# A change to a kernel

A Trainium2 kernel in Tile. Each change is traced through the code before it is run; then its result is given, and at the end why.

## The inputs

From the reference program:

~~~python
kernel_name = 'mk_gnn_resnorm_d2_gnn_r8_4ca959'
~~~

The reference program's inputs, by name, type and shape:

~~~text
x: float32 [1250, 512]
src: int32 [40000]
dst: int32 [40000]
edge_attr_64: float32 [40000, 64]
L0_gnn_ln1_g: float32 [512]
L0_gnn_ln1_b: float32 [512]
L0_gnn_Wl: float32 [512, 512]
L0_gnn_Wr: float32 [512, 512]
L0_gnn_att: float32 [8, 64]
L0_gnn_gat_bias: float32 [512]
L0_gnn_ln2_g: float32 [512]
L0_gnn_ln2_b: float32 [512]
L0_gnn_W1: float32 [512, 2048]
L0_gnn_b1: float32 [2048]
L0_gnn_W2: float32 [2048, 512]
L0_gnn_b2: float32 [512]
L1_gnn_W_e: float32 [64, 512]
L1_gnn_b_e: float32 [512]
L1_gnn_W1: float32 [512, 1024]
L1_gnn_b1: float32 [1024]
L1_gnn_g1: float32 [1024]
L1_gnn_beta1: float32 [1024]
L1_gnn_W2: float32 [1024, 512]
L1_gnn_b2: float32 [512]
L1_gnn_g2: float32 [512]
L1_gnn_beta2: float32 [512]
L1_gnn_eps: float32 []
~~~

## The kernel

This version passes the check below. Parts that the changes do not touch are left out, as marked.

~~~python
from contextlib import ExitStack
import concourse.bass as bass
import concourse.tile as tile
from concourse import mybir
from concourse._compat import with_exitstack
F32 = mybir.dt.float32
BF16 = mybir.dt.bfloat16
I32 = mybir.dt.int32
AF = mybir.ActivationFunctionType
OP = mybir.AluOpType
AX = mybir.AxisListType
PSUM = bass.MemoryType.PSUM
DRAM = bass.MemoryType.DRAM
P = 128
N = 1250
D = 512
HEADS = 8
CH = D // HEADS
# ... lines 19 to 21 left out
KD = D // P
NB = 10
PN = [128] * 9 + [98]
EP, ET = 125, 320
# ... lines 26 to 31 left out
TW = D + 2 * HEADS
BIG = 1e30
LN_EPS = 1e-5
NCH = [(0, 512), (512, 512), (1024, 226)]
@with_exitstack
def general_path(ctx, tc, x, src, dst, edge_attr, ln1_g, ln1_b, Wl, Wr, att, gat_bias,
# ... lines 38 to 65 left out
    const = ctx.enter_context(tc.tile_pool(name="const", bufs=1))
# ... lines 67 to 69 left out
    def row(ap, n, name, pool=const):
# ... lines 71 to 75 left out
    ident = const.tile([P, P], F32, name="ident")
    nc.vector.tensor_scalar(ident, jp, 0.0, None, op0=OP.is_equal)
# ... lines 78 to 87 left out
    ln_eps = const.tile([P, 1], F32, name="ln_eps")
# ... lines 89 to 93 left out
    first = const.tile([P, 3], F32, name="first")
# ... lines 95 to 102 left out
    cols = const.tile([P, 52], F32, name="cols")
    with tc.tile_pool(name="colsp", bufs=1) as cp, tc.tile_pool(name="colsq", bufs=1, space=PSUM) as cq:
        rows = cp.tile([52, P], F32, name="rows")
        at = 0
# ... lines 107 to 109 left out
        pt = cq.tile([P, 52], F32, name="pt")
# ... lines 111 to 119 left out
        nc.scalar.activation(rs, var, AF.Sqrt, bias=ln_eps)
        nc.vector.reciprocal(rs, rs)
    with tc.tile_pool(name="fillp", bufs=1) as fp:
# ... lines 123 to 134 left out
    with ExitStack() as s1:
        wp = s1.enter_context(tc.tile_pool(name="wp", bufs=1))
        np_ = s1.enter_context(tc.tile_pool(name="np", bufs=2))
        nq = s1.enter_context(tc.tile_pool(name="nq", bufs=1, space=PSUM))
# ... lines 139 to 143 left out
        sp = s1.enter_context(tc.tile_pool(name="sp", bufs=1))
        sw = s1.enter_context(tc.tile_pool(name="sw", bufs=1))
        sq = s1.enter_context(tc.tile_pool(name="sq", bufs=2, space=PSUM))
# ... lines 147 to 181 left out
        for t0 in range(0, ET, TG):
# ... lines 183 to 188 left out
            for t1 in range(t0, t0 + TG, 4):
                pr = sq.tile([EP, 4, P], F32, name="pr")
# ... lines 191 to 194 left out
                    same = sw.tile([EP, EP], BF16, name="same")
# ... lines 196 to 219 left out
        rs = np_.tile([P, NB], F32, name="rs", bufs=1)
        inverse_std(rs, mv[:, :, 1])
        for b in range(NB):
# ... lines 223 to 228 left out
            pt = nq.tile([P, KD, P], F32, name="pt1")
            for k in range(KD):
                nc.tensor.transpose(pt[:, k, :pn], h[:pn, k * P:(k + 1) * P], ident[:pn, :pn])
            hT = np_.tile([P, KD, P], F32, name="hT")
            nc.scalar.copy(hT[:, :, :pn], pt[:, :, :pn])
            for w, table in ((wl, xl_t), (wr, xr_t)):
                pm = nq.tile([P, D], F32, name="pm")
# ... lines 236 to 245 left out
    G = 8
    rec_read = None
    att_puts = []
    with ExitStack() as s2:
        ip = s2.enter_context(tc.tile_pool(name="ip", bufs=2))
        ep = s2.enter_context(tc.tile_pool(name="ep", bufs=2))
        eq = s2.enter_context(tc.tile_pool(name="eq", bufs=2, space=PSUM))
# ... lines 253 to 274 left out
        def same_dst(pool, psum, t0, n):
# ... lines 276 to 278 left out
            S = pool.tile([P, 4, P], F32, name="S")
# ... lines 280 to 282 left out
        for g0 in range(0, NT, G):
# ... lines 284 to 287 left out
            for q0 in range(0, g, 4):
# ... lines 289 to 294 left out
                xv = xr[:, :n, :]
# ... lines 296 to 318 left out
            pm = eq.tile([P, G * HEADS], F32, name="pm2", tag="ptr")
# ... lines 320 to 324 left out
            for q0 in range(0, g, 4):
                n = min(4, g - q0)
                t0 = g0 + q0
                S = same_dst(ep, eq, t0, n)
                xv = xl[:, q0:q0 + n, :].rearrange("p t (h c) -> p (t h) c", c=CH)
# ... lines 330 to 333 left out
                for j in range(n):
                    ps = eq.tile([P, D], F32, name="pnum", bufs=3)
# ... lines 336 to 359 left out
    with ExitStack() as s3:
        mp = s3.enter_context(tc.tile_pool(name="mp", bufs=1))
        mw = s3.enter_context(tc.tile_pool(name="mw", bufs=3))
        mq = s3.enter_context(tc.tile_pool(name="mq", bufs=2, space=PSUM))
        part = mp.tile([P, 3, TW + 1], F32, name="part")
# ... lines 365 to 454 left out
    with ExitStack() as s3:
        mp = s3.enter_context(tc.tile_pool(name="mp2", bufs=1))
        mw = s3.enter_context(tc.tile_pool(name="mw2", bufs=3))
        hp = s3.enter_context(tc.tile_pool(name="hp", bufs=2))
        hq = s3.enter_context(tc.tile_pool(name="hq", bufs=2, space=PSUM))
        rs = mp.tile([P, NB], F32, name="rs3")
# ... lines 461 to 463 left out
        for n0, nn in NCH:
            hT = hp.tile([P, KD, 512], F32, name="hT3", bufs=1)
# ... lines 466 to 484 left out
            for b in blocks:
                pn = PN[b]
                o = b * P - n0
                py = hq.tile([P, D], F32, name="py")
# ... lines 489 to 491 left out
                xv = x_sb[:pn, b, :]
# ... lines 493 to 498 left out
        for b in range(NB):
            pn = PN[b]
            xv = x_sb[:pn, b, :]
# ... lines 502 to 506 left out
    vp = ctx.enter_context(tc.tile_pool(name="vp", bufs=1))
# ... lines 508 to 512 left out
    with ExitStack() as s4:
        fp = s4.enter_context(tc.tile_pool(name="fp", bufs=3))
        fq = s4.enter_context(tc.tile_pool(name="fq", bufs=2, space=PSUM))
# ... lines 516 to 518 left out
        for t0 in range(0, NT, 4):
# ... lines 520 to 532 left out
            S = same_dst(fp, fq, t0, n)
# ... lines 534 to 540 left out
            for j in range(n):
                ps = fq.tile([P, D], F32, name="ps5")
# ... lines 543 to 551 left out
    with ExitStack() as s5:
        lp = s5.enter_context(tc.tile_pool(name="lp", bufs=1))
        lw = s5.enter_context(tc.tile_pool(name="lw", bufs=3))
        lq = s5.enter_context(tc.tile_pool(name="lq", bufs=2, space=PSUM))
        own = owners(lp)
        part = lp.tile([P, 3, D], F32, name="part5")
        for c, m in TC:
            nc.sync.dma_start(part[:m, c, :], aggc_t[c * P:c * P + m, :])
        hT = lp.tile([P, KD, N], F32, name="hT5")
# ... lines 561 to 603 left out
        for b in range(NB):
# ... lines 605 to 608 left out
            xv = x_sb[:pn, b, :]
            nc.vector.tensor_add(xv, xv, pt[:pn])
            row_stats(lw, mv, b, xv)
        rs = lp.tile([P, NB], F32, name="rs6")
# ... lines 613 to 619 left out
KB = [44, 40, 37, 35, 33, 32, 31, 29, 27, 25]
KO = [sum(KB[:b]) for b in range(NB)]
# ... lines 622 to 625 left out
CX = CH + 1
LEFT, RIGHT = 20, 44
MID = RIGHT - LEFT
XW = HEADS * CX
CN, GB = 5, 7
GN = 20
ORDER = range(NB - 1, -1, -1)
NEG = 1e38
# ... lines 634 to 638 left out
def gnn_kernel(ctx, tc, x, src, dst, edge_attr, ln1_g, ln1_b, Wl, Wr, att, gat_bias,
# ... lines 640 to 647 left out
    def scatter(table, idx, rows, bound, group):
        s = nc.gpsimd.indirect_dma_start(
            out=table, out_offset=bass.IndirectOffsetOnAxis(ap=idx, axis=0),
            in_=rows, in_offset=None, bounds_check=bound, oob_is_err=False)
        tc.declare_no_dep(s.ins, group=group, reason="rows are unique")
        tc.add_to_no_dep_group(group, s.ins)
        return s
    def gather(rows, table, idx):
        return nc.gpsimd.indirect_dma_start(
            out=rows, out_offset=None, in_=table,
# ... lines 658 to 662 left out
    const = ctx.enter_context(tc.tile_pool(name="const", bufs=1))
    def row(ap, n, name, pool=const):
        t = pool.tile([P, n], F32, name=name)
        nc.sync.dma_start(t, bass.AP(tensor=ap.tensor, offset=ap.offset, ap=[[0, P], [1, n]]))
        return t
    jp = const.tile([P, P], I32, name="jp")
    nc.gpsimd.iota(jp, pattern=[[1, P]], base=0, channel_multiplier=-1)
# ... lines 670 to 677 stand in the diff
            def __getattr__(self, name):
                def call(*args, **kw):
                    ins = getattr(engine, name)(*args, **kw)
                    if latest:
                        tc.add_manual_dep(ins.ins, latest["ins"].ins.name, no_sync, reason="order of the program")
# ... lines 683 to 692 left out
    cols = const.tile([P, 72], F32, name="cols")
# ... lines 694 to 696 left out
    order = const.tile([P, KD, P], F32, name="order")
    wr = const.tile([P, KD, D], F32, name="wr")
    nxr9 = const.tile([P, HEADS, CX], F32, name="nxr9")
    ncols = const.tile([P, 2 * KD], F32, name="ncols")
    src_v = src.rearrange("(e o) -> e o", o=1)
    def to_src(engine, s_f, s_n, b):
        ks = slice(KO[b], KO[b] + KB[b])
# ... lines 704 to 706 left out
    with ExitStack() as s0:
        kl = s0.enter_context(tc.tile_pool(name="kl", bufs=1))
        hT = kl.tile([P, KD, N], F32, name="hT")
        wl = kl.tile([P, KD, D], F32, name="wl")
        hn = kl.tile([P, NB, D], F32, name="hn")
        q_b = kl.tile([P, D], F32, name="q_b")
        so = kl.tile([P, NB, 4], F32, name="so")
        bad = kl.tile([P, 3], F32, name="bad")
        s_n = kl.tile([P, KB[NB - 1]], I32, name="s_n")
        s_f = kl.tile([P, KB[NB - 1]], F32, name="s_f")
        xn = kl.tile([P, D], F32, name="xn")
        xT = kl.tile([P, KD, P], F32, name="xT")
        rT = kl.tile([P, KD, P], F32, name="rT")
        ones = kl.tile([P, P], F32, name="ones")
        xs = [kl.tile([P, HEADS, CX], F32, name=f"xo{b}") for b in range(NB)]
        t = kl.tile([P, HEADS, CH], F32, name="t")
        kp = s0.enter_context(tc.tile_pool(name="kp", bufs=1))
        kq = s0.enter_context(tc.tile_pool(name="kq", bufs=1, space=PSUM))
        lq = s0.enter_context(tc.tile_pool(name="lq", bufs=2, space=PSUM))
        V, A, T = (inorder(e) for e in (nc.vector, nc.scalar, nc.tensor))
# ... lines 727 to 736 left out
        rows = kp.tile([72, P], F32, name="rows")
        at = 0
# ... lines 739 to 753 left out
        V.tensor_scalar(ident, jp, 0.0, None, op0=OP.is_equal)
        V.memset(ones, 1.0)
        V.memset(ln_eps, LN_EPS)
        same = kp.tile([P, 2, P], F32, name="same")
# ... lines 758 to 774 left out
        held = kp.tile([P, 1], F32, name="held")
        V.tensor_scalar(held, free, -1.0, 1.0, op0=OP.mult, op1=OP.add)
        past = kp.tile([P, 1], F32, name="past")
        V.tensor_scalar(past, free, float(KB[0]), None, op0=OP.mult)
# ... lines 779 to 781 left out
        V.tensor_scalar(f_d, ident[:EP, :EP], f_f, None, op0=OP.mult)
        pa = kq.tile([P, KD], F32, name="pa", tag="pka")
        T.transpose(pa, att_r, ident[:KD, :KD])
# ... lines 785 to 789 left out
        V.tensor_scalar(pos, ac, 0.0, None, op0=OP.is_gt)
# ... lines 791 to 799 left out
        line = kp.tile([P, NB], I32, name="line")
# ... lines 801 to 807 left out
        V.tensor_scalar(back_, back_, low_, None, op0=OP.add)
# ... lines 809 to 811 left out
        V.tensor_scalar(flip, rk, float(RIGHT), -2.0, op0=OP.is_ge, op1=OP.mult)
        V.tensor_scalar(sg, pos, 2.0, -1.0, op0=OP.mult, op1=OP.add)
        V.scalar_tensor_tensor(q, flip, 1.0, sg, op0=OP.add, op1=OP.mult)
        V.scalar_tensor_tensor(val, ac, 0.8, q, op0=OP.mult, op1=OP.mult)
        V.tensor_mul(ac, ac, sg)
# ... lines 817 to 823 stand in the diff
        ordering(0, val)
        rs = kp.tile([P, 2, NB], F32, name="rs")
        w_t = kp.tile([P, KD, D], F32, name="w_t")
        def stats(*blocks):
            for b in blocks:
# ... lines 829 to 831 left out
        def root(b0, b1_):
            A.activation(rs[:, 0, b0:b1_], mv[:, b0:b1_, 1], AF.Sqrt, bias=ln_eps)
        def spread(b0, b1_):
            V.reciprocal(rs[:, 0, b0:b1_], rs[:, 0, b0:b1_])
            V.scalar_tensor_tensor(rs[:, 1, b0:b1_], mv[:, b0:b1_, 0], -1.0, rs[:, 0, b0:b1_], op0=OP.mult, op1=OP.mult)
        def normed(engine, *blocks):
            for b in blocks:
                pn = PN[b]
                if engine is V:
                    V.tensor_scalar(hn[:pn, b, :], x_sb[:pn, b, :], mv[:pn, b, 0:1], rs[:pn, 0, b:b + 1],
                                    op0=OP.subtract, op1=OP.mult)
                else:
                    A.activation(hn[:pn, b, :], x_sb[:pn, b, :], AF.Identity,
                                 scale=rs[:pn, 0, b:b + 1], bias=rs[:pn, 1, b:b + 1])
                nc.sync.dma_start(hn_t[b * P:b * P + pn, :], hn[:pn, b, :])
        def turned(n0, nn):
            for k in range(KD):
                pt = lq.tile([P, 512], F32, name="pt1")
                for b in range(n0 // P, (n0 + nn + P - 1) // P):
                    pn = PN[b]
                    T.transpose(pt[:, b * P - n0:b * P - n0 + pn], hn[:pn, b, k * P:(k + 1) * P], ident[:pn, :pn])
                A.activation(hT[:, k, n0:n0 + nn], pt[:, :nn], AF.Identity,
                             scale=cols[:, 52 + k:53 + k], bias=cols[:, 56 + k:57 + k])
        pms = {}
        def product(b):
            pms[b] = pm = lq.tile([P, D], F32, name="pm")
            for k in range(KD):
                T.matmul(pm[:PN[b]], hT[:, k, b * P:b * P + PN[b]], wl[:, k, :], start=(k == 0), stop=(k == KD - 1))
        def taken(b):
            A.copy(xs[b][:PN[b], :, 1:], pms.pop(b)[:PN[b]].rearrange("p (h c) -> p h c", c=CH))
        def lin(*blocks):
            for b in blocks:
                o, pn = xs[b], PN[b]
                V.scalar_tensor_tensor(t[:pn], o[:pn, :, 1:], 0.25, q_b[:pn].rearrange("p (h c) -> p h c", c=CH),
                                       op0=OP.mult, op1=OP.mult)
                V.tensor_reduce(o[:pn, :, 0:1], t[:pn], axis=AX.X, op=OP.add)
                nc.sync.dma_start(xl_t[b * P:b * P + pn, :], o[:pn].rearrange("p h c -> p (h c)"))
# ... lines 869 to 873 left out
            pt = lq.tile([P, KD, P], F32, name="pt1")
# ... lines 875 to 878 left out
        for r in range(KD):
            pm = lq.tile([P, KD, P], F32, name="pm")
# ... lines 881 to 886 left out
        V.scalar_tensor_tensor(t4, all_, float(LEFT), t4, op0=OP.is_lt, op1=OP.add)
        V.scalar_tensor_tensor(t4, all_, float(RIGHT), t4, op0=OP.is_gt, op1=OP.add)
        V.scalar_tensor_tensor(t4, ac, 1e12, t4, op0=OP.is_gt, op1=OP.add)
# ... lines 890 to 894 left out
        pt = kq.tile([P, 72], F32, name="pt", tag="s")
# ... lines 896 to 938 left out
        V.tensor_tensor(d_f, d_i, d2_i, op=OP.is_gt)
# ... lines 940 to 998 left out
        first = kp.tile([P, NB], F32, name="first")
        V.tensor_scalar(first, kb, -1.0, float(E), op0=OP.mult, op1=OP.add)
        zero = kp.tile([1, HEADS, CX], F32, name="zero")
# ... lines 1002 to 1004 left out
        lin(4, 5)
        full = kp.tile([P, NB], F32, name="full")
        sl = so[:, NB - 1, :]
        V.scalar_tensor_tensor(sl[:, 0:1], sl[:, 0:1], held, past, op0=OP.mult, op1=OP.add)
        V.tensor_add(sl[:, 0:1], sl[:, 0:1], sv[:, 0:1])
        V.tensor_tensor(first, first, so[:, :, 0], op=OP.min)
        V.tensor_copy(w_i, first)
        gather(s_n, src_v, w_i[:, NB - 1:NB])
        V.tensor_copy(v_i, so[:, :, 2])
        V.scalar_tensor_tensor(sl[:, 2:3], sl[:, 2:3], held, sv[:, 2:3], op0=OP.mult, op1=OP.add)
        V.tensor_scalar(v_c, so[:, :, 2], float(N - 1), None, op0=OP.min)
        gather(xn, hn_t, v_c[:, NB - 1:NB])
# ... lines 1017 to 1021 left out
        product(7)
        taken(7)
        lin(6)
        skip = kp.tile([P, NB], F32, name="skip")
        V.tensor_sub(skip, so[:, :, 0], first)
        sh = kp.tile([P, NB, KB[0]], F32, name="sh")
        in_ = kp.tile([P, NB, KB[0]], F32, name="in_")
        shape = [P, NB, KB[0]]
        V.tensor_tensor(sh, kk[:, None, :].to_broadcast(shape), skip[:, :, None].to_broadcast(shape), op=OP.subtract)
        V.tensor_tensor(in_, sh, so[:, :, 1:2].to_broadcast(shape), op=OP.is_lt)
        V.scalar_tensor_tensor(ok, sh, 0.0, in_, op0=OP.is_ge, op1=OP.mult)
        lin(7)
        product(8)
        pb = kq.tile([1, 3], F32, name="pb", tag="s")
        T.matmul(pb, ones[:, 0:1], bad, start=True, stop=True)
        to_src(V, s_f, s_n, NB - 1)
        bad1 = kp.tile([1, 1], F32, name="bad1")
# ... lines 1039 to 1044 stand in the diff
        A.copy(sgn, q_b.rearrange("p (h c) -> p h c", c=CH)[:, :, LEFT:RIGHT])
        A.copy(undo, pu_)
        pg = kq.tile([P, KD], F32, name="pg", tag="s")
# ... lines 1048 to 1073 stand in the diff
            fdram = sa.enter_context(tc.tile_pool(name="fdram", bufs=1, space=DRAM))
            xb_t = fdram.tile([N + 1, D], F32, name="xb_t")
            xo_t = fdram.tile([NP, D], F32, name="xo_t")
            eps1 = row(eps, 1, "eps1", fast)
            nc.vector.tensor_scalar(eps1, eps1, 1.0, None, op0=OP.add)
            back = fast.tile([P, P], F32, name="back")
            nc.vector.tensor_scalar(back, jp, float(-V0), None, op0=OP.is_equal)
            lone = fast.tile([P, 1], F32, name="lone")
            nc.vector.tensor_scalar(lone, jp[:, 0:1], float(-VN), -0.1 * BIG, op0=OP.is_le, op1=OP.mult)
            s2 = sa.enter_context(ExitStack())
            early = {}
# ... lines 1085 to 1090 stand in the diff
        ap = s1.enter_context(tc.tile_pool(name="ap", bufs=1))
        sp = s1.enter_context(tc.tile_pool(name="sp", bufs=3))
        bp = s1.enter_context(tc.tile_pool(name="bp", bufs=1))
        aq = s1.enter_context(tc.tile_pool(name="aq", bufs=1, space=PSUM))
        V, A, T, G = (inorder(e) for e in (nc.vector, nc.scalar, nc.tensor, nc.gpsimd))
        def get(rows, table, idx):
            return G.indirect_dma_start(out=rows, out_offset=None, in_=table,
                                        in_offset=bass.IndirectOffsetOnAxis(ap=idx, axis=0))
        def heads(t):
            return t.rearrange("p (h c) -> p h c", c=CH)
        none = bp.tile([1, D], F32, name="none", tag="t")
        V.memset(none, -NEG)
        nc.sync.dma_start(xb_t[N:N + 1, :], none)
        low = ap.tile([P, HEADS], F32, name="low")
        V.memset(low, -0.1 * BIG)
        be_b = row(b_e, D, "be_b", ap)
        b2_1 = ap.tile([1, D], F32, name="b2_1")
# ... lines 1108 to 1113 stand in the diff
            for k in range(KD):
                after(nc.sync.dma_start(w1[:, k, :], W1[k * P:(k + 1) * P, :]), [ins], "behind the first gathers")
            for f in range(0, FF // P, 4):
                after(nc.sync.dma_start(w2[:, f:f + 4, :], W2[f * P:(f + 4) * P, :].rearrange("(f p) d -> p f d", p=P)),
                      [ins], "behind the first gathers")
        def normed_of(b):
            blk = dict(b=b, xn=bp.tile([P, D], F32, name="xn"))
            get(blk["xn"], hn_t, v_c[:, b:b + 1])
            return blk
        def slots_of(b):
# ... lines 1124 to 1126 left out
            for _ in range(3):
                yield
            to_src(V, s_f[:, 0:KB[b]], s_n[:, 0:KB[b]], b)
        def rows_of(blk):
            blk["xx"] = bp.tile([P, D], F32, name="xx", bufs=3)
            get(blk["xx"], x, v_c[:, blk["b"]:blk["b"] + 1])
        def place():
            yield "late"
            while held["ps"] == 2:
                yield
                yield "late"
            held["ps"] += 1
        def xr_of(blk):
            yield from place()
            pt = aq.tile([P, KD, P], F32, name="pt1", tag="pu", bufs=4)
            for k in range(KD):
                T.transpose(pt[:, k, :], blk["xn"][:, k * P:(k + 1) * P], ident)
            yield
            xT = bp.tile([P, KD, P], F32, name="xT", tag="t")
            for k in range(KD):
                A.activation(xT[:, k, :], pt[:, k, :], AF.Identity,
                             scale=ncols[:, k:k + 1], bias=ncols[:, KD + k:KD + k + 1])
            held["ps"] -= 1
            yield from place()
            pm = aq.tile([P, D], F32, name="pm", tag="pu", bufs=4)
# ... lines 1152 to 1158 stand in the diff
        def wr_order():
            w_t = w1[:, 0, :].rearrange("p (k d) -> p k d", k=KD)
            yield "late"
            pts = []
            for k in range(KD):
                pts.append(aq.tile([P, KD, P], F32, name="pt1", tag="pu", bufs=4))
                for r in range(KD):
                    T.transpose(pts[k][:, r, :], wr[:, r, k * P:(k + 1) * P], ident)
            yield
            for k in range(KD):
                A.copy(w_t[:, k, :], pts[k].rearrange("p r n -> p (r n)"))
            yield "late"
            pms = []
            for r in range(KD):
                pms.append(aq.tile([P, KD, P], F32, name="pm", tag="pu", bufs=4))
                for k in range(KD):
                    T.matmul(pms[r][:, k, :], w_t[:, k, r * P:(r + 1) * P], order[:, k, :], start=True, stop=True)
            yield
# ... lines 1177 to 1183 stand in the diff
            V.bn_stats(st, t)
            V.bn_aggr(mv, st)
            rs = sp.tile([P, 2], F32, name="rs")
            A.activation(rs[:, 0:1], mv[:, 1:2], AF.Sqrt, bias=ln_eps)
            yield
            V.reciprocal(rs[:, 0:1], rs[:, 0:1])
            V.scalar_tensor_tensor(rs[:, 1:2], mv[:, 0:1], -1.0, rs[:, 0:1], op0=OP.mult, op1=OP.mult)
            A.activation(o, t, AF.Identity, scale=rs[:, 0:1], bias=rs[:, 1:2])
        def head_of(blk):
            acc = blk["acc"]
            if "xx" not in blk:
                rows_of(blk)
            yield from place()
            pt = aq.tile([P, KD, P], F32, name="pt3", tag="pu", bufs=4)
            for k in range(KD):
                T.transpose(pt[:, k, :], acc[:, k * P:(k + 1) * P], ident)
            yield
            aT = bp.tile([P, KD, P], F32, name="aT")
            for k in range(KD):
                A.activation(aT[:, k, :], pt[:, k, :], AF.Identity, bias=gcols[:, k:k + 1])
            held["ps"] -= 1
            yield
            yield from place()
            px = aq.tile([P, KD, P], F32, name="px", tag="pu", bufs=4)
            for k in range(KD):
                T.matmul(px[:, k, :], aT[:, k, :], undo[:, k, :], start=True, stop=True)
            for _ in range(3):
                yield
            V.tensor_add(acc, px.rearrange("p k n -> p (k n)"), blk["xx"])
            held["ps"] -= 1
            held["head"] = 0
            while held["h"]:
                yield
            held["h"] = 1
            h = bp.tile([P, D], F32, name="h")
            yield from norm(blk["acc"], h)
            y = blk["xx"]
            V.tensor_add(y, y, blk["acc"])
            held["acc"] -= 1
            while held["hT"] == 2:
                yield
            held["hT"] += 1
            yield from place()
            pt = aq.tile([P, KD, P], F32, name="pt2", tag="pu", bufs=4)
            for k in range(KD):
                T.transpose(pt[:, k, :], h[:, k * P:(k + 1) * P], ident)
            held["h"] = 0
            yield
            hT = bp.tile([P, KD, P], F32, name="hT", bufs=2)
            for k in range(KD):
                A.activation(hT[:, k, :], pt[:, k, :], AF.Identity,
                             scale=cols[:, 60 + k:61 + k], bias=cols[:, 64 + k:65 + k])
# ... lines 1236 to 1242 stand in the diff
            for f in range(nf + 3):
                if f < nf:
                    pus.append(aq.tile([P, P], F32, name="pu", tag="pu", bufs=4))
                    for k in range(KD):
                        T.matmul(pus[f], w1[:, k, f * P:(f + 1) * P], hT[:, k, :], start=(k == 0), stop=(k == KD - 1))
                if 0 < f <= nf:
                    uTs.append(bp.tile([P, P], F32, name="uT", bufs=4))
                    A.activation(uTs[f - 1], pus[f - 1], AF.Gelu, bias=cols[:, f - 1:f])
                if f == nf:
                    held["hT"] -= 1
                    if not b:
                        A.activation(sp.tile([P, 1], F32, name="none_"), ln_eps, AF.Sqrt)
                if f >= 3:
                    T.matmul(py, uTs[f - 3], w2[:, f - 3, :], start=False, stop=(f == nf + 2))
                yield
            others.append(end_of(b, y, py))
# ... lines 1259 to 1264 stand in the diff
            nc.sync.dma_start(xo_t[b * P:(b + 1) * P, :], xo)
            xb = order.rearrange("p k n -> p (k n)")
            V.tensor_add(xb, xo, be_b)
            for _ in range(4 if b else 0):
                yield
# ... lines 1270 to 1272 left out
            tc.declare_no_dep(s.ins, group="xb", reason="rows are unique")
# ... lines 1274 to 1280 left out
        def step_others():
            if done and not held["head"]:
                held["head"] = 1
                others.append(head_of(done.pop(0)))
            for t in list(others):
                step(t)
        def step_lates():
            todo = list(lates)
            lates.clear()
# ... lines 1290 to 1296 stand in the diff
        def drain(what, most):
            while held[what] > most:
                step_others()
                part()
                step_lates()
        def scores(g, c):
            c0, cn = g["cuts"][c]
            xg = gp.tile([P, CN, XW], F32, name="xg")
            for j in range(cn):
                at = KO[g["b"]] + g["k0"] + c0 + j
                get(xg[:, j, :], xl_t, src_i[:, at:at + 1])
            z = ap.tile([P, CN, XW], F32, name="z")
            z4, x4 = (t.rearrange("p n (h c) -> p n h c", c=CX)[:, :cn] for t in (z, xg))
            nxr = g["blk"]["nxr"]
            for op, c_, d_ in ((OP.max, 0, RIGHT + 1), (OP.min, RIGHT + 1, CX)):
                V.tensor_tensor(z4[:, :, :, c_:d_], x4[:, :, :, c_:d_],
                                nxr[:, None, :, c_:d_].to_broadcast([P, cn, HEADS, d_ - c_]), op=op)
            zm = z4[:, :, :, LEFT + 1:RIGHT + 1]
            V.tensor_tensor(zm, zm, sgn[:, None, :, :].to_broadcast([P, cn, HEADS, MID]), op=OP.mult)
            V.tensor_reduce(g["S"][:, c0:c0 + cn, :].rearrange("p n h -> p (n h)"),
                            z[:, :cn, :].rearrange("p n (h c) -> p (n h) c", c=CX), axis=AX.X, op=OP.add)
            g["xg"].append(xg)
        def softmax(g):
            n, S, blk = g["n"], g["S"], g["blk"]
            m_old = blk["m"]
            m = sp.tile([P, HEADS], F32, name="m")
            V.tensor_reduce(m, S[:, :n, :].rearrange("p n h -> p h n"), axis=AX.X, op=OP.max)
            V.tensor_tensor(m, m, m_old, op=OP.max)
            V.tensor_copy(S[:, n, :], m_old)
            blk["m"] = m
            g["w"] = w = sp.tile([P, GN + 1, HEADS], F32, name="w")
            V.tensor_tensor(S[:, :n + 1, :], S[:, :n + 1, :], m[:, None, :].to_broadcast([P, n + 1, HEADS]),
                            op=OP.subtract)
            A.activation(w[:, :n + 1, :], S[:, :n + 1, :], AF.Exp)
# ... lines 1331 to 1357 stand in the diff
                drain("acc", 2)
                held["acc"] += 1
                blk["den"] = gd
                blk["acc"] = bp.tile([P, D], F32, name="acc", bufs=3)
                ins = A.copy(blk["acc"], pacc)
                if g["b"] == ORDER[0]:
                    load_ffn(ins)
                return
            acc = blk["acc"]
            den = sp.tile([P, HEADS], F32, name="den")
            V.tensor_mul(den, blk["den"], r)
            V.tensor_add(den, den, gd)
            blk["den"] = den
            if not g["last"]:
                V.tensor_mul(heads(acc), heads(acc), r[:, :, None].to_broadcast([P, HEADS, CH]))
                V.tensor_add(acc, acc, pacc)
                return
            rd = sp.tile([P, 2, HEADS], F32, name="rd")
            V.tensor_scalar(rd[:, 0, :], den, 1e-16, None, op0=OP.add)
            V.reciprocal(rd[:, 0, :], rd[:, 0, :])
            V.tensor_mul(rd[:, 1, :], rd[:, 0, :], r)
            if g["b"] == NB - 1:
                V.tensor_mul(heads(acc), heads(acc), r[:, :, None].to_broadcast([P, HEADS, CH]))
                V.tensor_add(acc, acc, pacc)
                pa = aq.tile([P, D], F32, name="pa", tag="pu", bufs=4)
                T.matmul(pa, back, acc, start=True, stop=True)
                pd = aq.tile([P, 2, HEADS], F32, name="pd", tag="pu", bufs=4)
                T.matmul(pd[:, 0, :], back, den, start=True, stop=True)
                T.matmul(pd[:, 1, :], back, blk["m"], start=True, stop=True)
                over["acc"] = ap.tile([P, D], F32, name="oacc")
                A.copy(over["acc"], pa)
                over["den"] = ap.tile([P, HEADS], F32, name="oden")
                A.copy(over["den"], pd[:, 0, :])
                over["m"] = ap.tile([P, HEADS], F32, name="om")
                A.activation(over["m"], pd[:, 1, :], AF.Identity, bias=lone)
                V.tensor_mul(heads(acc), heads(acc), rd[:, 0, :, None].to_broadcast([P, HEADS, CH]))
            else:
                V.tensor_mul(heads(acc), heads(acc), rd[:, 1, :, None].to_broadcast([P, HEADS, CH]))
                t = bp.tile([P, D], F32, name="t")
                V.tensor_mul(heads(t), heads(pacc), rd[:, 0, :, None].to_broadcast([P, HEADS, CH]))
                V.tensor_add(acc, acc, t)
            done.append(blk)
        over = {}
        groups = []
        for b in ORDER:
            cuts = [(0, 20), (20, 16), (36, 8)] if b == 0 else parts(KB[b], GN)
            for k0, n in cuts:
                groups.append(dict(b=b, k0=k0, n=n, first=(k0 == 0), last=(k0 + n == KB[b]), cuts=parts(n, CN), xg=[]))
        groups[0]["cuts"] = [(0, 2)] + [(2 + a, k) for a, k in parts(groups[0]["n"] - 2, CN)]
        blk = dict(b=ORDER[0], nxr=nxr9)
        before = merging = ahead = weighing = None
        for i, g in enumerate(groups):
            if g["first"]:
                if i:
                    blk, ahead = ahead, None
                blk["m"] = low
                if g["b"] == 0:
                    drain("acc", 2)
# ... lines 1416 to 1422 stand in the diff
                if c == nc_ - 1:
                    softmax(g)
                if c == 0:
                    if not i:
                        others.append(wr_order())
                    if g["first"] and g["b"] != ORDER[-1]:
                        others.append(slots_of(g["b"] - 1))
                        ahead = normed_of(g["b"] - 1)
                    if g is groups[-1]:
                        rows_of(blk)
                    weighing = weigh(before) if before else None
                if c == min(1, nc_ - 1) and merging:
                    merge(merging)
# ... lines 1436 to 1441 stand in the diff
                quota = 4 if ready else 3
                for _ in range(todo):
# ... lines 1444 to 1459 stand in the diff
            part()
            step_lates()
        return V, A, T
    def begin(s2, early):
        er = s2.enter_context(tc.tile_pool(name="er", bufs=1, side="right"))
        early["ep"] = ep = s2.enter_context(tc.tile_pool(name="ep", bufs=2, side="right"))
# ... lines 1466 to 1483 left out
    def second(s2, early, xb_t, xo_t, eps1, back, V, A, T):
        vp = s2.enter_context(tc.tile_pool(name="vp", bufs=1))
        v1, v2, we, ep = (early[k] for k in ("v1", "v2", "we", "ep"))
        x_out = vp.tile([P, NB, D], F32, name="x_out")
        hT = vp.tile([P, KD, N], F32, name="hT5")
        z1 = vp.tile([P, 2 * KD, N], F32, name="z1")
        ready = {3: [(0, 512), (1152, N - 1152)], 6: [(512, 384)], 7: [(896, P)], 8: [(1024, P)]}
        order_ = [c for b in sorted(ready) for c in ready[b]]
        st1 = vp.tile([P, 2 * KD, len(order_), 6], F32, name="st1")
        lw = s2.enter_context(tc.tile_pool(name="lw2", bufs=2))
        lq = s2.enter_context(tc.tile_pool(name="lq2", bufs=1, space=PSUM))
        def first_dense(c, pool=None, T=nc.tensor, A=nc.scalar, V=nc.vector):
            n0, nn = c
            i = order_.index(c)
            for f in range(2 * KD):
                pz = (pool or lq).tile([P, 512], F32, name="pz")
                for k in range(KD):
                    T.matmul(pz[:, :nn], v1[:, k, f * P:(f + 1) * P], hT[:, k, n0:n0 + nn],
# ... lines 1502 to 1505 left out
        with ExitStack() as s3:
            xp_ = s3.enter_context(tc.tile_pool(name="xsp", bufs=9))
            eq = s3.enter_context(tc.tile_pool(name="eq", bufs=2, space=PSUM))
            hq = s3.enter_context(tc.tile_pool(name="hq", bufs=1, space=PSUM))
            pend = {u: ea for u, ea in zip(spans, early["features"])}
            def turn(b, e0, en, c0, cn, act=nc.scalar):
                at = spans.index((b, e0, en))
# ... lines 1513 to 1528 left out
            def edges(b, at0, cn, eaT, pd):
                for j in range(0, cn, 2):
# ... lines 1531 to 1538 left out
                    xv = xs[:, :m, :]
# ... lines 1540 to 1559 left out
            for n, (b, e0, en, c0, cn) in enumerate(units):
# ... lines 1561 to 1567 left out
                ahead = turn(*units[n + 1], nc.scalar if n else A) if n + 1 < len(units) else None
# ... lines 1569 to 1583 left out
        lp = s2.enter_context(tc.tile_pool(name="lp", bufs=1))
# ... lines 1585 to 1615 left out
        def add_back(f, i):
# ... lines 1617 to 1623 left out
            xv = x_out[:, full[0]:full[0] + nb, f * P:(f + 1) * P]
            V.tensor_add(xv, xv, pt[:, :nb, :])
            for b in blocks:
                pn = PN[b]
                if pn < P:
                    xv = x_out[:pn, b, f * P:(f + 1) * P]
# ... lines 1630 to 1642 left out
        rs = lp.tile([P, NB], F32, name="rs6")
# ... lines 1644 to 1689 left out
~~~

## The check

Each version is built for the chip and then run in the instruction-level simulator with its race detector on. The run must end, and the outputs must be finite and agree with the reference within bounds. A version can fail by a data race, a semaphore race, a deadlock, NaN or inf, wrong values, a read of memory that it has not written, or a refusal by the build. The simulator fills memory that was never written with NaN and refuses most reads of bytes that still belong to an earlier tile. Tile gives a tile its slot at its first write; tiles of one tag take their slots in the order in which the code first writes them, while other ready work may be reordered; a deadlock over slots is found when the kernel is built.

## Change 1, to the kernel above

~~~diff
--- before.py
+++ after.py
@@ -670,8 +670,7 @@
     ident = const.tile([P, P], F32, name="ident")
     ln_eps = const.tile([P, 1], F32, name="ln_eps")
     def inverse_std(rs, var):
-        nc.scalar.activation(rs, var, AF.Sqrt, bias=ln_eps[:rs.shape[0]])
-        nc.vector.reciprocal(rs, rs)
+        nc.gpsimd.tensor_scalar(rs, var, LN_EPS, -0.5, op0=OP.add, op1=OP.pow)
     def inorder(engine):
         latest = {}
         class Kept:
@@ -817,7 +816,7 @@
         V.tensor_scalar(t4, ac, 1e-12, None, op0=OP.is_lt)
         V.tensor_add(val, val, t4)
         V.tensor_scalar(rk, rk, low_, None, op0=OP.subtract)
-        orders = [order, *(kl.tile([P, KD, P], F32, name=f"order{i}") for i in range(2))]
+        orders = [order, *(kp.tile([P, KD, P], F32, name=f"order{i}") for i in range(2))]
         def ordering(i, v):
             for k in range(KD):
                 V.tensor_scalar(orders[i][:, k, :], jp, rk[:, k:k + 1], v[:, k:k + 1], op0=OP.is_equal, op1=OP.mult)
@@ -1039,6 +1038,26 @@
         V.tensor_reduce(bad1, pb, axis=AX.X, op=OP.max)
         V.tensor_scalar(flag, bad1, 1.0, None, op0=OP.min)
         taken(8)
+        pt = lq.tile([P, KD, P], F32, name="pt1")
+        for k in range(KD):
+            T.transpose(pt[:, k, :], xn[:, k * P:(k + 1) * P], ident)
+        A.mul(ncols, cols[:, 52:60], -1.0)
+        for k in range(KD):
+            A.activation(xT[:, k, :], pt[:, k, :], AF.Identity,
+                         scale=ncols[:, k:k + 1], bias=ncols[:, KD + k:KD + k + 1])
+        product(9)
+        taken(9)
+        lin(8, 9)
+        V.memset(nxr9[:, :, 0:1], -NEG)
+        pr = lq.tile([P, KD, P], F32, name="pt1")
+        for r in range(KD):
+            for k in range(KD):
+                T.matmul(pr[:, r, :], wr[:, k, r * P:(r + 1) * P], xT[:, k, :], start=(k == 0), stop=(k == KD - 1))
+        A.copy(rT, pr)
+        pm = lq.tile([P, KD, P], F32, name="pm")
+        for r in range(KD):
+            T.matmul(pm[:, r, :], rT[:, r, :], order[:, r, :], start=True, stop=True)
+        A.copy(nxr9[:, :, 1:], pm.rearrange("p k n -> p (k n)").rearrange("p (h c) -> p h c", c=CH))
         pu_ = lq.tile([P, KD, P], F32, name="pt1")
         for k in range(KD):
             T.transpose(pu_[:, k, :], orders[2][:, k, :], ident)
@@ -1048,26 +1067,6 @@
         for k in range(KD):
             T.matmul(pg[:, k:k + 1], order[:, k, :], cols[:, 68 + k:69 + k], start=True, stop=True)
         A.copy(gcols, pg)
-        A.mul(ncols, cols[:, 52:60], -1.0)
-        product(9)
-        taken(9)
-        lin(8, 9)
-        pt = lq.tile([P, KD, P], F32, name="pt1")
-        for k in range(KD):
-            T.transpose(pt[:, k, :], xn[:, k * P:(k + 1) * P], ident)
-        for k in range(KD):
-            A.activation(xT[:, k, :], pt[:, k, :], AF.Identity,
-                         scale=ncols[:, k:k + 1], bias=ncols[:, KD + k:KD + k + 1])
-        V.memset(nxr9[:, :, 0:1], -NEG)
-        pr = lq.tile([P, KD, P], F32, name="pt1")
-        for r in range(KD):
-            for k in range(KD):
-                T.matmul(pr[:, r, :], wr[:, k, r * P:(r + 1) * P], xT[:, k, :], start=(k == 0), stop=(k == KD - 1))
-        A.copy(rT, pr)
-        pm = lq.tile([P, KD, P], F32, name="pm")
-        for r in range(KD):
-            T.matmul(pm[:, r, :], rT[:, r, :], order[:, r, :], start=True, stop=True)
-        A.copy(nxr9[:, :, 1:], pm.rearrange("p k n -> p (k n)").rearrange("p (h c) -> p h c", c=CH))
     def short_path():
         with ExitStack() as sa:
             fast = sa.enter_context(tc.tile_pool(name="fast", bufs=1))
@@ -1085,6 +1084,7 @@
             with ExitStack() as s1:
                 V, A, T = attention(s1, xb_t, xo_t, back, lone, lambda: begin(s2, early))
             second(s2, early, xb_t, xo_t, eps1, back, V, A, T)
+    H2 = P // 2
     def attention(s1, xb_t, xo_t, back, lone, follow):
         sg = s1.enter_context(ExitStack())
         gp = sg.enter_context(tc.tile_pool(name="gp", bufs=GB, side="right"))
@@ -1108,6 +1108,8 @@
         nc.sync.dma_start(b2_1, b2[None, :])
         one = ap.tile([1, P], F32, name="one")
         V.memset(one, 1.0)
+        fold = ap.tile([P, H2], F32, name="fold")
+        V.tensor_add(fold, ident[:, 0:H2], ident[:, H2:P])
         w1 = ap.tile([P, KD, FF], F32, name="w1")
         w2 = ap.tile([P, FF // P, D], F32, name="w2")
         def load_ffn(ins):
@@ -1152,7 +1154,7 @@
             for k in range(KD):
                 T.matmul(pm, xT[:, k, :], wr[:, k, :], start=(k == 0), stop=(k == KD - 1))
             yield
-            blk["nxr"] = nxr = bp.tile([P, HEADS, CX], F32, name="nxr", bufs=2)
+            blk["nxr"] = nxr = bp.tile([P, HEADS, CX], F32, name="nxr") if blk["b"] % 2 == 0 else nxr9
             A.copy(nxr[:, :, 1:], heads(pm))
             held["ps"] -= 1
             V.memset(nxr[:, :, 0:1], -NEG)
@@ -1177,7 +1179,7 @@
             for r in range(KD):
                 A.copy(wr[:, r, :], pms[r].rearrange("p k n -> p (k n)"))
         done, ready, going, others, lates = [], [], [], [], []
-        held = dict(acc=0, hT=0, head=0, h=0, ps=0)
+        held = dict(acc=0, hT=0, head=0, h=0, ps=0, py=0)
         def norm(t, o):
             mv = sp.tile([P, 2], F32, name="mv2")
             st = sp.tile([P, 6], F32, name="st2")
@@ -1236,7 +1238,8 @@
             held["ps"] -= 1
             ready.append((blk["b"], y, hT))
         def body_of(b, y, hT):
-            py = aq.tile([P, D], F32, name="py", bufs=2)
+            py = aq.tile([P, D], F32, name="py")
+            held["py"] = 1
             nf = FF // P
             pus, uTs = [], []
             T.matmul(py, one, b2_1, start=True, stop=False)
@@ -1259,6 +1262,7 @@
         def end_of(b, y, py):
             yield
             V.tensor_add(y, y, py)
+            held["py"] = 0
             xo = bp.tile([P, D], F32, name="xo")
             yield from norm(y, xo)
             yield
@@ -1290,7 +1294,7 @@
             for t in todo:
                 step(t)
         def part():
-            if not going and ready:
+            if not going and ready and not held["py"]:
                 going.append(body_of(*ready.pop(0)))
             if going and next(going[0], 0) == 0:
                 going.pop()
@@ -1331,27 +1335,44 @@
         def row_of(g, j):
             c = [i for i, (c0, cn) in enumerate(g["cuts"]) if c0 <= j < c0 + cn][0]
             return g["xg"][c][:, j - g["cuts"][c][0], :].rearrange("p (h c) -> p h c", c=CX)[:, :, 1:]
-        def add_up(g, j):
-            T.matmul(heads(g["pacc"]), ident, row_of(g, j), start=(j == 0), stop=(j == g["n"] - 1))
+        def add_up(g, j, i):
+            row = row_of(g, j)
+            for k in range(2):
+                r = slice(k * H2, k * H2 + H2)
+                T.matmul(heads(g["sums"][i * H2:i * H2 + H2, k, :]), ident[r, r], row[r], start=not g["at"][i],
+                         stop=g["at"][i] == g["rows"][i] - 1)
+            g["at"][i] += 1
         def weigh(g):
             w, n = g["w"], g["n"]
             g["gd"] = gd = sp.tile([P, HEADS], F32, name="gd")
             V.tensor_reduce(gd, w[:, :n, :].rearrange("p n h -> p h n"), axis=AX.X, op=OP.add)
-            g["pacc"] = aq.tile([P, D], F32, name="pacc", bufs=2)
+            g["sums"] = aq.tile([P, 2, D], F32, name="sums")
+            g["at"], g["rows"] = [0, 0], [sum((cn + 1 - i) // 2 for _, cn in g["cuts"]) for i in range(2)]
             for c, (c0, cn) in enumerate(g["cuts"]):
                 na = 1 if g is groups[-1] else (cn + c % 2) // 2
                 xv = g["xg"][c][:, na:cn, :].rearrange("p n (h c) -> p n h c", c=CX)[:, :, :, 1:]
                 V.tensor_mul(xv, xv, w[:, c0 + na:c0 + cn, :, None].to_broadcast([P, cn - na, HEADS, CH]))
-                for j in range(c0, c0 + cn):
-                    if j < c0 + na:
-                        xv = row_of(g, j)
-                        for h in range(HEADS):
-                            A.activation(xv[:, h, :], xv[:, h, :], AF.Copy, scale=w[:, j, h:h + 1])
+                for j in range(c0, c0 + na):
+                    xv = row_of(g, j)
+                    for h in range(HEADS):
+                        A.activation(xv[:, h, :], xv[:, h, :], AF.Copy, scale=w[:, j, h:h + 1])
                     if g["quota"] > 0:
                         g["quota"] -= 1
                         part()
-                    add_up(g, j)
+                while g["quota"] > 0:
+                    g["quota"] -= 1
+                    part()
+                for j in range(cn):
+                    add_up(g, c0 + j // 2 if j % 2 else c0 + cn - 1 - j // 2, j % 2)
                 yield
+        def taken(g):
+            g["ab"] = [bp.tile([P, D], F32, name="ab0", tag="t"), bp.tile([P, D], F32, name="ab1")]
+            for k in range(2):
+                A.copy(g["ab"][k], g["sums"][:, k, :])
+        def folded(g):
+            g["pacc"] = pacc = aq.tile([P, D], F32, name="pacc")
+            for k in range(2):
+                T.matmul(pacc[k * H2:k * H2 + H2, :], fold, g["ab"][k], start=True, stop=True)
         def merge(g):
             blk, r, gd, pacc = g["blk"], g["w"][:, g["n"], :], g["gd"], g["pacc"]
             if "acc" not in blk:
@@ -1416,7 +1437,7 @@
                     held["acc"] += 1
                     blk.update(over)
             g["blk"] = blk
-            g["S"] = sp.tile([P, GN + 1, HEADS], F32, name="S")
+            g["S"] = sp.tile([P, GN + 1, HEADS], F32, name="S", bufs=2)
             nc_ = len(g["cuts"])
             for c in range(nc_):
                 scores(g, c)
@@ -1436,6 +1457,8 @@
                 if c == 2 and g["first"] and ahead:
                     others.append(xr_of(ahead))
                 step_others()
+                if c == 0 and merging:
+                    taken(merging)
                 todo = 0
                 if weighing:
                     todo = len(before["cuts"]) - c if c == nc_ - 1 else 1
@@ -1444,16 +1467,22 @@
                     before["quota"] = quota
                     next(weighing, 0)
                     quota = before["quota"]
+                if c == 0 and merging:
+                    folded(merging)
                 for _ in range(quota):
                     part()
                 step_lates()
             merging, before = before, g
+        taken(merging)
+        folded(merging)
         merge(merging)
         before["quota"] = 0
         for _ in weigh(before):
             pass
         sg.close()
         follow()
+        taken(before)
+        folded(before)
         merge(before)
         while going or done or ready or others:
             step_others()
~~~

### Trace

1. The hunks, in order.
- a. `inverse_std`: ScalarE Sqrt and VectorE reciprocal become one GpSimd `tensor_scalar` with add and pow.
- b. `order0`, `order1` move from pool `kl` to `kp`.
- c, d. The `xT`/`rT`/`nxr9` block moves ahead of `pu_` and `pg`; tags `pt1`, `pm` of `lq`.
- e, f. `H2 = 64`; new SBUF tile `fold` [128, 64].
- g. `nxr`: one slot for even blocks, `nxr9` for odd blocks.
- h to k. `py` goes to one PSUM slot, gated by `held["py"]` in `body_of`, `end_of`, `part`.
- l. `add_up` writes `sums` [128, 2, 512] by 64×64 tiles; new `taken` (`ab0` on tag `t`, `ab1`) and `folded` (`pacc`, one slot).
- m. `S` goes to 2 slots.
- n and o. Calls of `taken` and `folded` in the loop and tail.

2. Hunk a. The operands in the printed call shape, `rs6` and `mv`, are SBUF pool tiles, so GpSimd's lack of a PSUM port is not touched if the second dense stage calls it as `general_path` does. The Trainium skill does not say whether GpSimd takes pow. No explicit wait was in the removed lines.

3. Hunks b to d. `kl` and `kp` are both entered on `s0` and both have `bufs=1`; the lifetime is equal. `A.mul(ncols, ...)` precedes the `xT` activations. `xn` comes from `gather(xn, hn_t, ...)` printed earlier. Tag `pt1` with 2 slots: `pt` is read by the activations, `pr` by `A.copy(rT, pr)`, then `pu_` takes the slot of `pt`, long free. `pm`: `product(9)`, `taken(9)`, then the new `pm`, read by the copy into `nxr9`. Every reader is issued before the slot is asked for again.

4. PSUM in `aq`. Before: `pu` 4 + `py` 2 + `pacc` 2 = 8 banks. After: `pu` 4 + `py` 1 + `sums` 4096 B = 2 + `pacc` 1 = 8 banks, 16384 B of 16384 B. It fits exactly.

5. SBUF in the attention stage, per partition: `fold` +256 B, `ab1` +2048 B, `nxr` −2080 B (8 × 65 × 4), `S` −672 B (21 × 8 × 4). `ab0` shares tag `t`, already 2048 B. Net −448 B.

6. `add_up` geometry. For k = 0, `ident[0:64, 0:64]` and `row[0:64]` both start at partition 0; for k = 1 both start at 64. The output is partitions `i*64` onward of bank k. Row tile k always writes bank k. The Trainium skill, "PSUM — Partial Sum Buffer", states that different row tiles may not access one bank at once while different column tiles may. Here bank 0 sees row tile 0 only and bank 1 row tile 64 only, which is the permitted pattern. Groups i = 0 and i = 1 share a bank but use quadrants 0–1 and 2–3, so one `start` does not clear the other's bits.

7. Row coverage. cn = 5: j = 0..4 gives rows 4, 0, 3, 1, 2 with i = 0, 1, 0, 1, 0. Counts 3 and 2 match `(cn + 1 - i) // 2`. cn = 2 (first cut of group 0): rows 1, 0, counts 1 and 1. cn = 4: rows 3, 0, 2, 1. Each row is added once, and `stop` falls on the last of each i. A group with only one row would leave half of `sums` unwritten; `parts` is left out, and the printed groups are 20, 16, 8. All scaling of the cut is now issued before its matmuls.

8. The fold. `ab[k][i*64+p]` holds sum i for node k*64+p. `fold[q, m]` is 1 for q = m and q = m + 64, so `fold.T @ ab[k]` adds both halves into `pacc[k*64+m]`. Both matmuls use all 128 rows and differ in column tile and quadrants, each with its own `start`. The two inputs of `V.tensor_add(fold, ...)` start at partition 0, and `ident` was written in `s0`. The result equals the old `pacc`.

9. Slot of `sums`. In trip i, `before` is group i−1 and `merging` group i−2. At c = 0, `taken(merging)` is written before `next(weighing, 0)`, where the new `sums` is first written. The ScalarE copies depend only on matmuls issued in trip i−1. Trip 1 has no `merging` and takes the free slot. In the tail, `taken(merging)` precedes `weigh(before)`. No cycle forms here.

10. Slot of `pacc`. `folded` at c = 0 of trip i; `merge` at c = 1 of the same trip reads it; the next `folded` is a trip later. Does `merge` ever come first? Only if `nc_` is 1, when `min(1, nc_ - 1)` is 0. The smallest printed group has 8 rows, two cuts of at most `CN` = 5; KB values 25 to 40 with `GN` = 20 give groups above 5 if `parts` splits evenly (40 → 20+20, 25 → 13+12), which the left-out line decides.

11. Tag `t`, one slot: `none`, `xT`, `t`, now `ab0`. `ab0` is written in `taken` and read in `folded` within one c = 0 pass. Between them run `weigh` and `part()`, and `body_of` allocates no `t` tile. Could `xT` of `xr_of` still be open when `ab0` is written? `xr_of` is appended at c = 2 and first yields "late": the transposes run at that `step_lates`, the `xT` activations at c = 3 `step_others`, the matmuls at c = 3 `step_lates`. If `held["ps"]` is 2, the `xT` write is followed by `held["ps"] -= 1` and a place at the next late step, and late steps end each pass. Even with `ab0` copied while `xT` is open, the readers of `xT` would come on TensorE after `folded`'s matmuls, a cycle. That needs the `xT` write at a c = 0 `step_others`, one pass late; the body of `step` is left out. This stays possible, not shown.

12. `nxr`. `xr_of` for block b−1 starts in the first group of block b. Block 8 takes the `bp` slot; block 7 overwrites `nxr9` during block 8, after all `scores` of block 9 were issued, and Tile orders the write after those reads. Block 6 reuses the slot during block 7, after block 8's last reader. Column 0 is set again by `V.memset(nxr[:, :, 0:1], -NEG)`.

13. `py`. `held["py"] = 1` is set on the first `next` of `body_of`, in the same `part()` call, and cleared just after `V.tensor_add(y, y, py)`. A new body starts only after the reader is issued. `drain` and the final loop call `step_others`, which advances `end_of`, so the flag clears. `while g["quota"] > 0` counts down regardless.

14. `S` with 2 slots. `weigh` and `merge` read `w`, not `S`; the last reader of `S` is the Exp in the group's own `softmax`. Two slots suffice.

15. Weighing. No certain fault appears. Possible ones, by order met: a build refusal of GpSimd pow or of the 64×64 tiles, then a slot cycle on tag `t`. The riskiest new access is the tiled write into `sums`; the index `g["sums"][i * H2:i * H2 + H2, k, :]` with `r` tied to k keeps each row tile in its own bank. The forecast is a pass.

Verdict before the run: it passes the check (chance of passing: 66 in 100).

### Result

The version deadlocked.

~~~text
DeadlockException: Deadlock detected!
Tile sums_1296 (needed by I-1314, InstMatmult from kernel.py::679) is waiting for a slot of tag 'sums' (without tag= or offset=, a tile's tag is its name) of pool 'aq' (bufs=1); all of that tag's slots are held by sums_1121.
Tile ab0_1290 (needed by I-1292, InstTensorCopy from kernel.py::679) is waiting for a slot of tag 't' of pool 'bp' (bufs=1); all of that tag's slots are held by xT_1285.
Tile xg_1536 (needed by I-1539, InstDMACopy from kernel.py::679) is waiting for a slot of tag 'xg' (without tag= or offset=, a tile's tag is its name) of pool 'gp' (bufs=7); all of that tag's slots are held by xg_1088, xg_1150, xg_1203, xg_1264, xg_1330, xg_1408, xg_1469.
If the tiles on a line above must be live at the same time, raise bufs= for their tag or give some of them another tag.
  line 1715, in kernel: with _tile.TileContext(nc) as tc:
~~~

## Trying a fix

Step 11 described this cycle: `xT_1285` is the open `xT`, `ab0_1290` the copy waiting for tag `t`, and `sums_1296` waits because `sums_1121` is not yet copied out. The drain must use tag `t` nowhere; one `ab` tile, used twice, supplies that without more SBUF.

~~~diff
--- before.py
+++ after.py
@@ -1367,11 +1367,9 @@
                 yield
         def taken(g):
-            g["ab"] = [bp.tile([P, D], F32, name="ab0", tag="t"), bp.tile([P, D], F32, name="ab1")]
-            for k in range(2):
-                A.copy(g["ab"][k], g["sums"][:, k, :])
-        def folded(g):
             g["pacc"] = pacc = aq.tile([P, D], F32, name="pacc")
             for k in range(2):
-                T.matmul(pacc[k * H2:k * H2 + H2, :], fold, g["ab"][k], start=True, stop=True)
+                ab = bp.tile([P, D], F32, name="ab")
+                A.copy(ab, g["sums"][:, k, :])
+                T.matmul(pacc[k * H2:k * H2 + H2, :], fold, ab, start=True, stop=True)
         def merge(g):
             blk, r, gd, pacc = g["blk"], g["w"][:, g["n"], :], g["gd"], g["pacc"]
@@ -1468,6 +1466,4 @@
                     next(weighing, 0)
                     quota = before["quota"]
-                if c == 0 and merging:
-                    folded(merging)
                 for _ in range(quota):
                     part()
@@ -1475,5 +1471,4 @@
             merging, before = before, g
         taken(merging)
-        folded(merging)
         merge(merging)
         before["quota"] = 0
@@ -1483,5 +1478,4 @@
         follow()
         taken(before)
-        folded(before)
         merge(before)
         while going or done or ready or others:
~~~

Each `ab` is read by a matmul written directly after its copy, and both precede the next write of `sums`, so these waits point backward in program order and `xT` plays no part. `pacc` is asked for after the previous `merge`. SBUF stays level, since `ab` replaces `ab1`. The second copy now waits for the first fold matmul. What remains is a fault hidden behind the deadlock, such as the 64-row matmuls. Chance of passing: 80 in 100.

The patched version passed the check.

The run confirms that the slot cycle is gone; no hunk is proven alone, and the version was not run on a chip. The patch cures the fault. It gives up the issue of the fold behind the weighing and the second copy's independence from the first fold. "The drain must use tag `t` nowhere" is too strong: only a first write while `xT` awaits its readers closes the cycle.

## Why change 1 failed

The deciding rule comes from the slots and from `inorder`: a one-slot tag gives its slot on only after the old tile's last reader, and each engine keeps program order. So no work that waits for a new tile of tag `t` may be queued ahead of the `xT` matmuls. Before the change nothing of that tag was written between `step_others()` and `step_lates()` of a pass.

On a chip. The build stops while the instructions are being ordered, so no program exists and nothing reaches a chip.

The trace in hindsight. Step 11 left the cycle open: "This stays possible, not shown." It assumed an undelayed `xr_of`, "the `xT` activations at c = 3 `step_others`", which needs at least four cuts in the block's first group and a free place. The printed code guarantees neither. With `CN` = 5 a group of at most 15 rows can have three cuts, as the even split assumed in step 10 gives for `KB[8]` = 27 (14+13) and `KB[7]` = 29 (15+14), and the pass after c = 2 is then c = 0 of the next group. In a four-cut group, one turn of `while held["ps"] == 2` shifts it likewise. Block 9 comes first in `ORDER`, and `merging` is empty in trips 0 and 1, so the `xr_of` started there is likely spared; later ones are exposed. Step 11 also named only `folded` as the blocked TensorE work; the `add_up` matmuls come first. Step 9's "No cycle forms here" was false: the copy from `sums` also needs the `ab0` slot, so the copies do not "depend only on matmuls issued in trip i−1". Step 11's "one pass late" was false as well, since after three cuts the c = 0 pass is the undelayed one. Step 15 listed the cycle on tag `t` last among the possible faults and so forecast a pass. The 64×64 tiles, which it also doubted, passed the check in the patched version.

To carry over. When a new tile joins a one-slot tag in a kernel whose engines are held in program order, check every generator that yields between writing and reading a tile of that tag, for each group length and each delay loop. The new tile's first write must never fall inside that gap while work that depends on it is queued ahead of the old tile's readers.
